# A change to a kernel

A Trainium2 kernel in raw Bass. Each change is traced through the code before it is run; then its result is given, and at the end why.

## The inputs

From the reference program:

~~~python
kernel_name = 'mk_seq_preln_d2_jaxref_r8_48e5ea'
~~~

The reference program's inputs, by name, type and shape:

~~~text
L0_attn_x: float32 [2, 1024, 256]
L0_attn_ln_q_g: float32 [256]
L0_attn_ln_q_b: float32 [256]
L0_attn_Wq: float32 [256, 256]
L0_attn_bq: float32 [256]
L0_attn_ln_kv_g: float32 [256]
L0_attn_ln_kv_b: float32 [256]
L0_attn_Wkv: float32 [256, 512]
L0_attn_bkv: float32 [512]
L0_attn_ln_h_g: float32 [16]
L0_attn_ln_h_b: float32 [16]
L0_attn_Wo: float32 [256, 256]
L0_attn_bo: float32 [256]
L0_ffn_w_router: float32 [64, 256]
L0_ffn_wg: float32 [64, 256, 176]
L0_ffn_wv: float32 [64, 256, 176]
L0_ffn_wo: float32 [64, 176, 256]
L0_ffn_swg: float32 [256, 176]
L0_ffn_swv: float32 [256, 176]
L0_ffn_swo: float32 [176, 256]
L1_attn_w_q_a: float32 [256, 192]
L1_attn_q_a_ln_w: float32 [192]
L1_attn_w_q_b: float32 [192, 3072]
L1_attn_w_kv_a: float32 [256, 128]
L1_attn_kv_a_ln_w: float32 [64]
L1_attn_w_kv_b: float32 [64, 4096]
L1_attn_w_o: float32 [2048, 256]
L1_ffn_W1: float32 [1024, 256]
L1_ffn_W2: float32 [256, 1024]
L1_ffn_W3: float32 [1024, 256]
~~~

## The kernel

This version passes the check below. Parts that the changes do not touch are left out, as marked.

~~~python
from contextlib import ExitStack
import numpy as np
import concourse.bass as bass
from concourse import mybir
ALU = mybir.AluOpType
ACT = mybir.ActivationFunctionType
AX = mybir.AxisListType
F32 = mybir.dt.float32
BF16 = mybir.dt.bfloat16
F32R = mybir.dt.float32r
U32 = mybir.dt.uint32
P = 128
B, S, D = 2, 1024, 256
T = B * S // P
TB = S // P
# ... lines 16 to 27 left out
def tables():
# ... lines 29 to 40 left out
    rope = np.stack([np.concatenate([c, c], 1), np.concatenate([-s, s], 1)], axis=1)
    rope = rope.reshape(TB, P, 2, 64).transpose(1, 0, 2, 3)
# ... lines 43 to 49 left out
class Mem:
    def __init__(self, nc, ctx, suffix=""):
        self.nc, self.ctx, self.suffix, self.sems = nc, ctx, suffix, []
    def sb(self, name, shape, dt=F32):
        return self.ctx.enter_context(self.nc.sbuf_tensor(name + self.suffix, shape, dt))
    def ps(self, name, shape, dt=F32):
        return self.ctx.enter_context(self.nc.psum_tensor(name + self.suffix, shape, dt))
    def sem(self, name):
        self.sems.append(self.nc.alloc_semaphore(name))
        return self.sems[-1]
    def free_semaphores(self):
        self.nc.clear_and_free_semaphores(self.sems)
        self.nc.all_engine_barrier()
def sems(m, prefix, names):
    return {n: m.sem(f"{prefix}_{n}") for n in names.split()}
def layernorm_stats(nc, m, name, x, mean_var, rstd, t0=0, t1=T):
    with ExitStack() as ctx, nc.Block() as block:
        layernorm_stats_in(block, Mem(nc, ctx), m, name, x, mean_var, rstd, t0, t1)
def layernorm_stats_in(block, l, m, name, x, mean_var, rstd, t0=0, t1=T, loaded=None, again=None,
                       taken=None):
# ... lines 70 to 74 left out
    def _(dve):
# ... lines 76 to 80 left out
        for t in range(t0, t1):
            if taken is None:
                dve.wait_ge(d["stats_done"], t - t0 + 1)
            else:
                dve.wait_ge(taken[1], t1 - t0)
            dve.bn_aggr(mean_var[:, t, :], stats[:, t, :]).then_inc(d["aggr_done"], 1)
        dve.wait_ge(d["aggr_done"], t1 - t0)
# ... lines 88 to 90 left out
        dve.reciprocal(rstd[:, t0:t1], std[:, 0, t0:t1]).then_inc(d["rstd_done"], 1)
        if again is not None:
            dve.wait_ge(d["rstd_done"], 1)
            dve.tensor_tensor(again[:, :], var, rstd[:, :], ALU.mult).then_inc(d["half_done"], 1)
            dve.wait_ge(d["half_done"], 1)
            dve.tensor_tensor(again[:, :], again[:, :], rstd[:, :], ALU.mult).then_inc(d["var_done"], 1)
# ... lines 97 to 109 left out
def three_passes(pe, out, terms):
    n = 0
    for a_head, a_rest, b_head, b_rest in terms:
        for a, b in ((a_head, b_head), (a_head, b_rest), (a_rest, b_head)):
            i = pe.matmul(out, a, b, start=n == 0, stop=n == 3 * len(terms) - 1)
            n += 1
    return i
def split_weights(block, m, name, weights):
    headed, resting = m.sem(f"{name}_headed"), m.sem(f"{name}_rest")
    @block.scalar
    def _(act):
        for whole, head, _ in weights:
            for k in range(whole.shape[1]):
                act.activation(head[:, k, :], whole[:, k, :], ACT.Copy).then_inc(headed, 1)
    def rests(eng, of):
        n = 0
        for i, (whole, head, rest) in enumerate(weights):
            for k in range(whole.shape[1]):
                n += 1
                if i == of:
                    eng.wait_ge(headed, n)
                    eng.tensor_tensor(rest[:, k, :], whole[:, k, :], head[:, k, :], ALU.subtract).then_inc(resting, 1)
# ... lines 132 to 242 left out
def l0_project(nc, m, c, x, mean_var, rstd, norm_var, slots, zero, cleared, w_qkv, bias_qkv, g_h, b_h, rot, qT, kT, v, duplicated):
    NH = 2 * H0
    with ExitStack() as ctx:
# ... lines 246 to 285 left out
        with nc.Block() as block:
# ... lines 287 to 292 left out
            def _(dve):
# ... lines 294 to 304 left out
                def normalise(t, u):
                    reuse(dve, xT_done, t, 1)
                    dve.tensor_scalar(xh[:, :], x[:, t, :], mean_var[:, t, 0:1], rstd[:, bass.ds(t, 1)],
                                      ALU.subtract, ALU.mult).then_inc(xh_done, 1)
# ... lines 309 to 336 left out
                def scale(t, u):
# ... lines 338 to 366 left out
            def _(pool):
                def parts(t, u):
                    q, k = stack[:, u, 0:H0, :], stack[:, u, H0:NH, :]
                    def slot(s, i):
# ... lines 371 to 374 left out
                    pool.tensor_tensor(rest[:, :, :], val[:, u], stack[:, u, :, 0:HD], ALU.subtract).then_inc(r1_done, 1)
                    pool.wait_ge(p2_done, t + 1)
                    pool.tensor_tensor(slot(q, 5), rest[:, 0:H0], slot(q, 4), ALU.subtract).then_inc(p3_done, 1)
                    pool.tensor_tensor(slot(k, 2), rest[:, H0:NH], slot(k, 4), ALU.subtract).then_inc(p3_done, 1)
# ... lines 379 to 387 left out
            def _(act):
# ... lines 389 to 392 left out
                def turned_x(t, u):
                    act.wait_ge(xT_done, t + 1)
                    reuse(act, qkv_done, t, 2)
                    act.activation(xhT[:, u, :, :], xT_ps[:, u, 0:DK * P].rearrange("p (k n) -> p k n", k=DK),
                                   ACT.Copy).then_inc(xhT_done, 1)
# ... lines 398 to 412 left out
                def first_part(t, u):
                    act.wait_ge(val_done, t + 1)
                    reuse(act, turned, t, 2, 4)
                    act.activation(stack[:, u, :, 0:HD], val[:, u], ACT.Copy).then_inc(p1_done, 1)
                def more_parts(t, u):
                    act.wait_ge(r1_done, t + 1)
                    act.activation(stack[:, u, :, 4 * HD:5 * HD], rest[:, :, :], ACT.Copy).then_inc(p2_done, 1)
                def evacuate(b, t, u, banks=range(4)):
                    for i in banks:
# ... lines 422 to 424 left out
                        act.activation(dst, turn_ps[0:ROWS0, i], ACT.Copy).then_inc(evacuated, 1)
# ... lines 426 to 504 left out
def l0_attend(nc, m, c, qT, kT, v, att, duplicated):
# ... lines 506 to 514 left out
    with ExitStack() as ctx:
# ... lines 516 to 554 left out
        with nc.Block() as block:
            @block.tensor
            def _(pe):
# ... lines 558 to 603 left out
                def step(g, previous, s, left):
                    rows = rows_of(s, left)
# ... lines 606 to 631 left out
            def _(dve):
# ... lines 633 to 635 left out
                def parts(g, qh):
# ... lines 637 to 645 left out
                    dve.scalar_tensor_tensor(row_rests, row_maxima, -1.0, by_tile[:, 0], ALU.mult,
                                             ALU.subtract).then_inc(r_done, 1)
# ... lines 648 to 650 left out
                    dve.tensor_tensor(by_tile[:, 2], row_rests, by_tile[:, 1], ALU.subtract).then_inc(parts_done, 1)
# ... lines 652 to 680 left out
            def _(act):
                def weight(g, s, j):
# ... lines 683 to 694 left out
                def copy_out(g, qh):
                    act.wait_ge(pv_done, g * 16 + (FREE_W + 8 * qh + 8))
                    act.wait_ge(oT_done, g * 2 + (FREE_T + qh - 1))
                    act.activation(outT[:, qh, :], o_ps[:, :], ACT.Copy).then_inc(o_copied, 1)
# ... lines 699 to 733 left out
def layer0_attention(nc, m, c, a, work, x_dram, loaded, slots, zero, cleared):
    with ExitStack() as ctx:
# ... lines 736 to 741 left out
        mean_var = l.sb("mean_var", [P, T, 2])
        rstd = l.sb("rstd", [P, T])
# ... lines 744 to 747 left out
        qT = l.sb("qT", [P, B, H0, S], BF16)
        kT = l.sb("kT", [P, B, H0, S], BF16)
# ... lines 750 to 755 left out
NE, TOPK, FE = 64, 6, 176
# ... lines 757 to 762 left out
ROWS = OVER0 + NOVER * P
# ... lines 764 to 793 left out
def load_over(eng, a, slots, over_table, i, rows, wgv, wo, sem):
    own = eng.value_load(over_table[0:1, bass.ds(i, 1)], min_val=0, max_val=NE - 1)
    region = slots[OVER0:ROWS, :].rearrange("(e p) d -> e p d", p=P)
    eng.dma_start(rows, region[bass.ds(i, 1)].rearrange("o p d -> (o p) d")).then_inc(sem, 16)
    load_expert(eng, wgv, wo, sem, *(a[f"L0_ffn_w{s}"][bass.ds(own, 1)].rearrange("o r n -> (o r) n") for s in "gvo"))
def moe_experts(nc, m, c, a, slots, wgv, wo, bufs, over_table, over_rows, over_first, over_loaded):
    NG4 = NE // QUAD
    with ExitStack() as ctx:
        l = Mem(nc, ctx)
        rows = l.sb("rows", [P, QUAD, 2, D])
# ... lines 804 to 832 left out
        with nc.Block() as block:
# ... lines 834 to 952 left out
            def _(act):
                def head_up(g, b):
# ... lines 955 to 958 left out
                    act.activation(gv_head[:, b % 2].rearrange("p k n -> p (k n)"),
                                   wgv[:, b % QUAD].rearrange("p k n -> p (k n)"), ACT.Copy).then_inc(d["gv_headed"], 1)
                def head_down(g, b):
# ... lines 962 to 965 left out
                    act.activation(o_head[:, b % QUAD], wo[:, b % QUAD], ACT.Copy).then_inc(d["o_headed"], 1)
                def head_hidden(g, b):
# ... lines 968 to 971 left out
                    act.activation(h_head[:, b], hid[:, b % 2], ACT.Copy).then_inc(d["h_headed"], 1)
                def copy_out(g, b):
# ... lines 974 to 979 left out
                    act.activation(out[:, b % 2], y_ps[:, :, :], ACT.Copy).then_inc(d["y_copied"], 1)
# ... lines 981 to 1002 left out
            def _(dve):
# ... lines 1004 to 1012 left out
                def quad(g):
                    for b in range(QUAD):
# ... lines 1015 to 1025 left out
                        dve.tensor_tensor(h_rest[:, b], hid[:, b % 2], h_head[:, b], ALU.subtract).then_inc(d["h_rested"], 1)
# ... lines 1027 to 1156 left out
H1, DN, DR, DV, R, QLR = 16, 128, 64, 128, 64, 192
QC = QLR // 2
KV = R + DR
RMS_EPS = 1e-6
SM1 = float(DN + DR) ** -0.5
HP = H1 // 2
def moe_stream(nc, m, c, a, att, x_dram, x, slot, weight, over_table, slots, cleared, w_a, w_q, w_o1, kv_gain, rope):
# ... lines 1164 to 1166 left out
    with ExitStack() as ctx:
# ... lines 1168 to 1172 left out
        w_o = l.sb("w_o", [P, DK, D])
        bias_o = l.sb("bias_o", [P, D])
        stats = l.sb("ln2_stats", [P, 2, 6])
        mean_var = l.sb("mean_var2", [P, T, 2])
        eps = l.sb("eps2", [P, 1])
        std = l.sb("std2", [P, T])
        rstd = l.sb("rstd2", [P, T])
# ... lines 1180 to 1218 left out
        at_ps = l.ps("at_ps", [P, 512])
# ... lines 1220 to 1238 left out
        with nc.Block() as block:
            @block.sync
            def _(sp):
                sp.dma_start(w_o[:, :, :], a["L0_attn_Wo"].rearrange("(k p) n -> p k n", p=P)).then_inc(d["o_loaded"], 16)
# ... lines 1243 to 1258 left out
                sp.dma_start(rope[:, :, :, :], a["rope_table"]).then_inc(d["w_loaded"], 16)
# ... lines 1260 to 1267 left out
            def _(pool):
# ... lines 1269 to 1286 left out
                pool.wait_ge(d["scattered"], 16 * T * TOPK)
            @block.tensor
            def _(pe):
                def output(t):
                    if t == 0:
                        pe.wait_ge(d["o_loaded"], 32)
                    pe.wait_ge(d["at_copied"], t + 1)
# ... lines 1294 to 1368 left out
                def shared_up(n):
                    if n == 0:
                        pe.wait_ge(d["s_loaded"], LOADS)
                        pe.wait_ge(d["padded"], 1)
                        pe.wait_ge(d["abs_read"], H1)
                        pe.wait_ge(d["out_read"], H1)
                    reuse(pe, d["hid_done"], n, 1)
                    expert_up(pe, wgv, xT[:, :, n * PAIR:(n + 1) * PAIR], up_ps).then_inc(d["up_done"], 1)
                def shared_down(n, i):
                    pe.wait_ge(d["hid_done"], n + 1)
                    reuse(pe, d["sy_added"], 2 * n + i, 2)
                    if i == 0:
                        pe.wait_ge(d["added"], min(n + CHUNKS_AT + 1, T))
                    else:
                        pe.wait_ge(d["at_copied"], T)
# ... lines 1384 to 1416 left out
            def _(act):
# ... lines 1418 to 1422 left out
                def copy_attended(t):
                    act.wait_ge(d["at_turned"], t + 1)
                    reuse(act, d["y_done"], t, 2)
                    act.activation(attT[:, t % 2], at_ps[:, 0:D].rearrange("p (k n) -> p k n", k=DK), ACT.Copy
                                   ).then_inc(d["at_copied"], 1)
                def copy_x(t):
                    act.wait_ge(d["x_turned"], t + 1)
                    act.activation(xT[:, :, t * P:(t + 1) * P], x_ps[:, 0:D].rearrange("p (k n) -> p k n", k=DK),
                                   ACT.Copy).then_inc(d["x_copied"], 1)
                def copy_logits(t):
                    act.wait_ge(d["log_done"], t + 1)
                    act.activation(logits[:, t, :], l_ps[:, 0:NE], ACT.Copy).then_inc(d["log_copied"], 1)
                def deviation(t):
                    if t == 0:
                        act.wait_ge(d["eps_made"], 1)
                    act.wait_ge(d["aggr_done"], t + 1)
                    act.activation(std[:, t:t + 1], mean_var[:, t, 1:2], ACT.Sqrt, bias=eps[:, 0:1]
                                   ).then_inc(d["std_done"], 1)
                def copy_head(h):
                    act.wait_ge(d["w_turned"], h + 1)
                    reuse(act, d["out_done"], h, 2)
                    act.activation(turned[:, h % 2, :], turn_w, ACT.Copy).then_inc(d["w_copied"], 1)
                def read_head(h):
                    u = h % 2
                    act.wait_ge(d["abs_done"], h + 1)
                    for k in range(2):
                        i = act.activation(w_q[0:QC, k, h, 0:R], abs_w[0:QC, k * R:(k + 1) * R], ACT.Copy,
                                           scale=q_gain[:, k:k + 1])
# ... lines 1451 to 1496 left out
            def _(dve):
                def add_attended(t):
# ... lines 1499 to 1501 left out
                    dve.tensor_tensor(x[:, t, :], x[:, t, :], y_ps[:, 0:D], ALU.add).then_inc(d["added"], 1)
                    dve.wait_ge(d["added"], t + 1)
                    dve.bn_stats(stats[:, t % 2, :], x[:, t, :]).then_inc(d["stats_done"], 1)
                    dve.wait_ge(d["stats_done"], t + 1)
                    dve.bn_aggr(mean_var[:, t, :], stats[:, t % 2, :]).then_inc(d["aggr_done"], 1)
                def normalise(t):
                    dve.wait_ge(d["std_done"], t + 1)
                    dve.reciprocal(rstd[:, t:t + 1], std[:, t:t + 1]).then_inc(d["rstd_done"], 1)
                    dve.wait_ge(d["rstd_done"], t + 1)
# ... lines 1511 to 1526 left out
                def put(t):
# ... lines 1528 to 1547 left out
                    dve.tensor_tensor(jump[:, 1], history[:, t], opened[:, :], ALU.subtract).then_inc(d["jump_done"], 1)
# ... lines 1549 to 1566 left out
                    dve.tensor_copy(slot[:, t, :], slot_f[:, :]).then_inc(d["slot_done"], 1)
# ... lines 1568 to 1576 left out
                def softmax():
                    dve.wait_ge(d["indf_done"], T)
                    dve.tensor_tensor(logits[:, :, :], logits[:, :, :], top[:, :, 0:1].to_broadcast([P, T, NE]), ALU.subtract
                                      ).then_inc(d["shift_done"], 1)
                    dve.tensor_tensor(top_exp[:, :, :], top[:, :, 0:TOPK], top[:, :, 0:1].to_broadcast([P, T, TOPK]),
                                      ALU.subtract).then_inc(d["tsh_done"], 1)
                def weights():
# ... lines 1584 to 1589 left out
                    dve.tensor_tensor(weight[:, :, :], top_exp[:, :, :], einv[:, :].unsqueeze(2).to_broadcast([P, T, TOPK]),
# ... lines 1591 to 1609 left out
                dve.tensor_tensor(upper[:, :], ones[:, :], lower[:, :], ALU.subtract).then_inc(d["upper_made"], 1)
# ... lines 1611 to 1625 left out
                    if 0 <= s - 1 < T:
                        normalise(s - 1)
                    if 0 <= n < T // 2:
                        hidden(n)
                    if n > 0:
                        add_shared(n - 1, 0)
                        add_shared(n - 1, 1)
                    if s == T + 4:
                        softmax()
                        owners()
                weights()
# ... lines 1637 to 1650 stand in the diff
        ms = l.sb("a_ms", [P, 2])
        std = l.sb("a_std", [P, 2])
        stats = l.sb("x_stats", [P, 2, 6])
        var_eps = l.sb("x_vareps", [P, TB])
        x_std = l.sb("x_std", [P, TB])
        inv = l.sb("a_inv", [P, 2])
# ... lines 1657 to 1663 stand in the diff
        ones = q[:, :, :].rearrange("p (t w h) n -> p t w h n", t=TB, w=2)[:, :, :, 0, 0:R]
        x_ps = l.ps("x1_ps", [P, 512])
        a_ps = l.ps("a1_ps", [P, 512])
        at_ps = l.ps("at1_ps", [P, 512])
        q_ps = l.ps("q1_ps", [P, 2, 512])
        t_ps = l.ps("qt1_ps", [P, 2, 512])
        q_v = [q_ps[:, i, :].rearrange("p (h n) -> p h n", h=4) for i in range(2)]
        def combined(n):
            return (n + 1) * TOPK
        def before(eng, used, t, per=1):
            if not isinstance(t, int) or t + n0 > 0:
                eng.wait_ge(used, (t + n0) * per)
        with nc.Block() as block:
            @block.tensor
            def _(pe):
                def turn_x(t):
                    pe.wait_ge(d["xh_done"], t + (n0 + 1))
# ... lines 1681 to 1684 left out
                def project_a(t):
                    pe.wait_ge(d["xhT_done"], t + (n0 + 1))
                    before(pe, d["sq_done"], t, 2)
                    before(pe, d["qa_done"], t)
                    before(pe, d["k_mul_done"], t, 4)
                    for k in range(DK):
                        i = pe.matmul(a_ps[:, 0:QLR + KV], xhT[:, k, :], w_a[:, k, :], start=k == 0, stop=k == DK - 1)
                    i.then_inc(d["a_done"], 1)
                def turn_a(t):
                    pe.wait_ge(d["qa_done"], t + (n0 + 1))
                    pe.wait_ge(d["kf_done"], (t + (n0 + 1)) * 2)
                    before(pe, d["at_copied"], t, 2)
                    for k in range(2):
                        pe.transpose(at_ps[0:QC, k * P:(k + 1) * P], qa[:, k * QC:(k + 1) * QC], c.ident[:, :])
# ... lines 1699 to 1712 stand in the diff
                        pe.wait_ge(d["q_rot"], (t + n0) * 4 + (i + 1))
                        pe.wait_ge(d["q_abs"], (t + n0) * 4 + (i + 1))
                        pe.wait_ge(d["qT_done"], (t + n0) * 4 + (FREE_T + i - 1))
                        for j in range(4):
                            x = pe.transpose(t_ps[:, i % 2, j * P:(j + 1) * P], q[:, 4 * i + j, :], c.ident[:, :])
                        x.then_inc(d["turned"], 1)
                if b == 0:
                    pe.sem_inc(d["turned"], FREE_Q)
                turn_x(0)
                project_a(0)
# ... lines 1723 to 1741 left out
            def _(dve):
                def normalise(t):
                    before(dve, d["xT_done"], t)
                    dve.tensor_scalar(xh[:, :], x[:, t + n0, :], mean_var[:, t + n0, 0:1], rstd[:, bass.ds(t + n0, 1)],
                                      ALU.subtract, ALU.mult).then_inc(d["xh_done"], 1)
                def latents(t):
                    n = t + (n0 + 1)
# ... lines 1749 to 1753 left out
                    k_pe = a_ps[:, QLR + R:QLR + KV]
                    half = DR // 2
                    before(dve, d["at_done"], t)
                    dve.tensor_tensor(kro[:, 0, :], k_pe, rope[:, t, 0, :], ALU.mult).then_inc(d["k_mul_done"], 1)
                    dve.tensor_tensor(kro[:, 1, 0:half], k_pe[:, half:DR], rope[:, t, 1, 0:half], ALU.mult
                                      ).then_inc(d["k_mul_done"], 1)
                    dve.tensor_tensor(kro[:, 1, half:DR], k_pe[:, 0:half], rope[:, t, 1, half:DR], ALU.mult
# ... lines 1761 to 1764 left out
                    dve.tensor_tensor(kf[:, R:KV], kro[:, 0, :], kro[:, 1, :], ALU.add).then_inc(d["kf_done"], 1)
# ... lines 1766 to 1771 left out
                    dve.tensor_tensor(kf[:, 0:R], kf[:, 0:R], kv_gain[:, :], ALU.mult).then_inc(d["kf_done"], 1)
                def rotate(t, combining=False):
                    half = DR // 2
                    for i in range(4):
                        n = (t + n0) * 4 + (i + 1)
                        v = q_v[i % 2]
                        own, oth = q_own[:, i % 2], q_oth[:, i % 2]
                        def table(w, lo, hi):
                            return rope[:, t, w, lo:hi].rearrange("p (o e) -> p o e", o=1).to_broadcast([P, 4, hi - lo])
                        dve.wait_ge(d["q_abs"], n)
                        dve.tensor_tensor(own, v[:, :, R:KV], table(0, 0, DR), ALU.mult).then_inc(d["q_mul"], 1)
                        dve.tensor_tensor(oth[:, :, 0:half], v[:, :, R + half:KV], table(1, 0, half), ALU.mult
# ... lines 1784 to 1788 left out
                        dve.tensor_tensor(q[:, 4 * i:4 * i + 4, R:KV], own, oth, ALU.add).then_inc(d["q_rot"], 1)
                        if combining and t + 3 < TB and i < 3:
                            combine(t + 3, (2 * i, 2 * i + 1))
                if b == 0:
# ... lines 1793 to 1795 left out
                    dve.tensor_copy(lat_head[:, :, R:2 * R], ones[:, :, 0, :]).then_inc(d["ones_done"], 1)
                    dve.tensor_copy(lat_rest[:, :, R:2 * R], ones[:, :, 1, :]).then_inc(d["ones_done"], 1)
                def combine(t, some=range(TOPK)):
                    for j in some:
                        if j == 0:
                            dve.wait_ge(d[f"got{t % RING}"], (t // RING + 1) * TOPK * 16)
                        else:
                            dve.wait_ge(d["added"], t * TOPK + j)
                        dve.scalar_tensor_tensor(x[:, t, :], got[:, t % RING, j, :], weight[:, t, j:j + 1], x[:, t, :],
                                                 ALU.mult, ALU.add).then_inc(d["added"], 1)
                def moments(t):
                    dve.wait_ge(d["added"], combined(t))
                    dve.bn_stats(stats[:, t % 2, :], x[:, t, :]).then_inc(d["stats_done"], 1)
                    dve.wait_ge(d["stats_done"], t + 1)
                    dve.bn_aggr(mean_var[:, t, :], stats[:, t % 2, :]).then_inc(d["aggr_done"], 1)
                    dve.wait_ge(d["aggr_done"], t + 1)
                    dve.tensor_scalar(var_eps[:, t:t + 1], mean_var[:, t, 1:2], LN_EPS, None, ALU.add
                                      ).then_inc(d["x_eps_done"], 1)
                def scale(t):
# ... lines 1815 to 1826 stand in the diff
                    if t + 1 < TB:
                        latents(t + 1)
                    if t + 2 < TB:
                        scale(t + 2)
                        normalise(t + 2)
                    rotate(t, combining=True)
                if late is not None:
                    for t in range(2):
                        combine(t)
                        moments(t)
                        scale(t)
                        normalise(t)
                        if t == 0:
                            latents(0)
                    combine(2)
                    for t in range(TB):
                        combining_step(t)
                else:
# ... lines 1845 to 1850 stand in the diff
                    step(TB - 1)
            @block.scalar
            def _(act):
                def turned_x(t):
                    act.wait_ge(d["xT_done"], t + (n0 + 1))
                    before(act, d["a_done"], t)
                    act.activation(xhT[:, :, :], x_ps[:, 0:D].rearrange("p (k n) -> p k n", k=DK), ACT.Copy
                                   ).then_inc(d["xhT_done"], 1)
                def squares_of(t):
                    n = t + (n0 + 1)
                    act.wait_ge(d["a_done"], n)
# ... lines 1862 to 1868 left out
                def roots_of(t):
                    n = t + (n0 + 1)
                    act.wait_ge(d["eps_done"], n * 2)
                    act.activation(std[:, :], ms[:, :], ACT.Sqrt).then_inc(d["std_done"], 1)
                def turned_a(t):
                    n = t + (n0 + 1)
                    act.wait_ge(d["at_done"], n)
                    before(act, d["q_done"], t, 4)
                    act.activation(qaT[:, :, :], at_ps[0:QC, 0:2 * P].rearrange("p (k n) -> p k n", k=2), ACT.Copy
                                   ).then_inc(d["at_copied"], 1)
                    act.activation(kT[:, bass.ds(t * P, P)], at_ps[:, 2 * P:3 * P], ACT.Copy).then_inc(d["at_copied"], 1)
                def plain_q(t):
                    for i in range(4):
                        n = (t + n0) * 4 + (i + 1)
                        act.wait_ge(d["q_done"], n)
                        act.wait_ge(d["turned"], n)
                        act.activation(q[:, 4 * i:4 * i + 4, 0:R], q_v[i % 2][:, :, 0:R], ACT.Copy
                                       ).then_inc(d["q_abs"], 1)
                def turned_q(t):
                    for i in range(4):
                        act.wait_ge(d["turned"], (t + n0) * 4 + (i + 1 + FREE_Q))
                        act.activation(qT[:, 4 * i:4 * i + 4, bass.ds(t * P, P)],
                                       t_ps[:, i % 2, :].rearrange("p (h n) -> p h n", h=4), ACT.Copy
                                       ).then_inc(d["qT_done"], 1)
                def root(t):
                    if late is not None:
# ... lines 1895 to 1906 stand in the diff
                def step(t):
                    if not isinstance(t, int) or t + 1 < TB:
                        squares_of(t + 1)
                    if not isinstance(t, int) or t > 0:
                        turned_q(t - 1)
                    if not isinstance(t, int) or t + 1 < TB:
                        roots_of(t + 1)
                    if not isinstance(t, int) or t + 2 < TB:
                        root(t + 2)
                    plain_q(t)
# ... lines 1917 to 1924 left out
                step(TB - 1)
                turned_q(TB - 1)
            @block.gpsimd
            def _(pool):
                def fetch(t):
                    if t >= RING:
                        pool.wait_ge(d["added"], combined(t - RING))
                    for j in range(TOPK):
                        pool.indirect_dma_start(got[:, t % RING, j, :], None, slots, bass.IndirectOffsetOnAxis(
                            ap=slot[:, t, j:j + 1], axis=0)).then_inc(d[f"got{t % RING}"], 16)
# ... lines 1935 to 1940 stand in the diff
                    pool.tensor_copy(lat_head[:, t, 0:R], kf[:, 0:R]).then_inc(d["vh_done"], 1)
                    pool.wait_ge(d["vh_done"], t + (n0 + 1))
                    pool.tensor_tensor(lat_rest[:, t, 0:R], kf[:, 0:R], lat_head[:, t, 0:R], ALU.subtract
                                       ).then_inc(d["v_done"], 1)
                    if late is not None and t + 3 < TB:
                        fetch(t + 3)
def l1_attend(nc, m, c, d, b, qT, kT, lat_head, lat_rest, oT, w, parted, staged, scale, sums_dram, shiftT, x, w_o,
              mean_var, rstd, later=None, taken=None, preload=None):
    LAG = 3
    ROWS = [(qt, k0, min(512, (qt + 1) * P - k0)) for qt in range(TB) for k0 in range(0, (qt + 1) * P, 512)]
# ... lines 1951 to 1955 left out
    h0, p0 = H1 * b, HP * b
    FREE_S, FREE_W, FREE_O, FREE_M = 3, 3, 2, 2
    FREE_R = 3
    SUMS = 2 * S // P
    ADDED = TB * TOPK
    if later is not None:
        slot, weight, slots, got = later
    with ExitStack() as ctx:
        l = Mem(nc, ctx, f"_{b}")
# ... lines 1965 to 1967 left out
        k_head, k_rest = l.sb("k_head", [P, S], F32R), l.sb("k_rest", [P, S], F32R)
# ... lines 1969 to 1973 left out
        sums, inverse = parted[:, 0:SUMS], parted[:, SUMS:2 * SUMS]
        q_top = qT[:, :, :].bitcast(BF16).rearrange("p h (n e) -> p h n e", e=2)[:, :, :, 1]
        k_first = kT.bitcast(BF16).rearrange("p (n e) -> p n e", e=2)[:, :, 1]
        k_top = k_head[:, :].bitcast(BF16).rearrange("p (n e) -> p n e", e=2)[:, :, 1]
        with nc.Block() as block:
            @block.sync
            def _(sp):
                def move(h, u, pair, qh):
                    sp.wait_ge(d["o_read"], (h + h0) * 2 + (FREE_O + qh + 1))
                    sp.dma_start(oT[R * u:R * u + R, pair, qh * 512:qh * 512 + 512], staged[0:R, qh, :]
                                 ).then_inc(d[f"moved{qh}"], 16)
                    sp.dma_start(sums_dram[0:1, u, qh, :], staged[R:R + 1, qh, :]
                                 ).then_inc(d[f"moved{qh}"], 16)
                def gather(pair):
# ... lines 1988 to 1991 left out
                    sp.dma_start(sums, sums_dram[0].rearrange("u h (j e) -> (u h j) e", e=SUMS)
                                 ).then_inc(d["sums_loaded"], 16)
                def spread(pair):
# ... lines 1995 to 1997 left out
                    sp.dma_start(sums_dram[1].rearrange("u h (j e) -> (u h j) e", e=SUMS), inverse
# ... lines 1999 to 2024 left out
            def _(pe):
# ... lines 2026 to 2041 left out
                def scores(h, u_h, s, ahead):
# ... lines 2043 to 2046 left out
                    if kt == 0:
                        pe.wait_ge(d["q_rest_done"], (h + h0) * 2 + (qh + 1))
# ... lines 2049 to 2060 left out
                def outputs(h, s):
                    qh, kt, c0 = COLS[s]
                    pe.wait_ge(d["w_rest_done"], (h + h0) * NC + (FREE_R + s + 1))
# ... lines 2064 to 2069 left out
                def head(h, u, ahead, behind=True):
                    for s in range(NC):
                        if s == 0:
                            pe.wait_ge(d["k_rest_done"], 2 * b + 2)
# ... lines 2074 to 2095 left out
            def _(dve):
# ... lines 2097 to 2107 left out
                def evacuate(h, qh):
# ... lines 2109 to 2112 left out
                    dve.tensor_copy(staged[:, qh, :], o_ps[:, qh, :]).then_inc(d["o_read"], 1)
# ... lines 2114 to 2119 left out
                def normalise(pair):
                    n = pair + p0
                    dve.wait_ge(d["inv_loaded"], n * 32 + 32)
                    dve.tensor_tensor(oT[:, pair, :], oT[:, pair, :], scale[:, :], ALU.mult).then_inc(d["scaled"], 1)
                def query_rest(h, qh):
                    n = (h + h0) * 2 + (qh + 1)
                    dve.wait_ge(d["q_head_done"], n)
                    dve.tensor_tensor(q_rest[:, qh, :], qT[:, h, qh * 512:qh * 512 + 512], q_head[:, qh, :], ALU.subtract
                                      ).then_inc(d["q_rest_done"], 1)
                def combine(pair, j):
                    n = pair * TOPK + j
                    dve.wait_ge(d[f"late{j % 3}"], pair * 32 + (16 * (j // 3) + 16))
                    dve.wait_ge(d["added"], n + ADDED)
                    t = pair + TB
                    row = x[:, bass.ds(t, 1), :].rearrange("p o n -> p (o n)")
                    dve.scalar_tensor_tensor(row, got[:, j % 3, :], weight[:, bass.ds(t, 1), j], row, ALU.mult, ALU.add
                                             ).then_inc(d["added"], 1)
# ... lines 2137 to 2166 left out
                for n in range(2):
                    dve.wait_ge(d["k_head_done"], 2 * b + n + 1)
                    half = slice(n * 512, (n + 1) * 512)
                    dve.tensor_tensor(k_rest[:, half], kT[:, half], k_head[:, half], ALU.subtract
                                      ).then_inc(d["k_rest_done"], 1)
                    query_rest(0, n)
                dve.wait_ge(d["k_rest_done"], 2 * b + 2)
# ... lines 2174 to 2186 left out
            def _(act):
                def weights(h, s):
                    qh, kt, c0 = COLS[s]
                    act.wait_ge(d["s_done"], (h + h0) * NC + (s + 1))
                    act.wait_ge(d["w_rest_done"], (h + h0) * NC + (FREE_R + s - 2))
# ... lines 2192 to 2195 left out
                    act.activation(w_head[:, s % 3, c0:512], w[:, s % 3, c0:512], ACT.Copy
                                   ).then_inc(d["w_head_done"], 1)
                def query_head(h, qh):
                    if not (isinstance(h, int) and h + h0 == 0):
                        act.wait_ge(d["s_done"], (h + h0) * NC + (LAST[qh] + 1 - NC))
                    act.activation(q_head[:, qh, :], qT[:, h, qh * 512:qh * 512 + 512], ACT.Copy
                                   ).then_inc(d["q_head_done"], 1)
# ... lines 2203 to 2217 left out
                for n in range(2):
                    half = slice(n * 512, (n + 1) * 512)
                    act.activation(k_head[:, half], kT[:, half], ACT.Copy).then_inc(d["k_head_done"], 1)
# ... lines 2221 to 2228 left out
            def _(pool):
                def rest(h, s):
                    qh, kt, c0 = COLS[s]
                    pool.wait_ge(d["pv_done"], (h + h0) * NC + (FREE_W + s - 2))
                    pool.wait_ge(d["w_head_done"], (h + h0) * NC + (s + 1))
                    pool.tensor_tensor(w_rest[:, s % 3, c0:512], w[:, s % 3, c0:512], w_head[:, s % 3, c0:512],
                                       ALU.subtract).then_inc(d["w_rest_done"], 1)
                if b == 0:
                    pool.sem_inc(d["w_rest_done"], FREE_R)
                def fetch(h, i):
                    n = h * 3 + i
                    if n >= 3:
                        pool.wait_ge(d["added"], ADDED + n - 2)
                    pool.indirect_dma_start(got[:, i, :], None, slots, bass.IndirectOffsetOnAxis(
                        ap=slot[:, TB + n // TOPK, n % TOPK:n % TOPK + 1], axis=0)).then_inc(d[f"late{i}"], 16)
                if later is not None:
                    for h in range(H1):
# ... lines 2246 to 2249 left out
                else:
                    with pool.Fori(0, H1) as h:
                        for s in range(NC):
                            rest(h, s)
            if taken is None:
                @block.vector
                def _(dve):
                    dve.wait_ge(d["added"], T * TOPK)
                layernorm_stats_in(block, l, m, "ln3b", x, mean_var, rstd, t0=TB, t1=T)
            banks = [m_ps[:, 0], m_ps[:, 1], s_ps[:, 0], s_ps[:, 1], s_ps[:, 2]]
            y = [banks[t % len(banks)][:, 0:D] for t in range(TB)]
            l1_output(block, d, b, oT, w_o, x, y, ((h0 + H1) * NR + FREE_M, (h0 + H1) * NC + FREE_S), taken)
def l1_output(block, d, b, oT, w_o, x, y, free, taken=None):
    OPEN = 5
    n0, p0 = TB * b, HP * b
    @block.tensor
    def _(pe):
        def product(t, p):
            return pe.matmul(y[t], oT[:, p, t * P:(t + 1) * P], w_o[:, p, :], start=p == 0, stop=p == HP - 1)
        pe.wait_ge(d["scaled"], p0 + HP - 1)
        pe.wait_ge(d["max_done"], free[0])
        for t in range(OPEN):
            if t == 2:
                pe.wait_ge(d["w_done"], free[1])
            for p in range(HP - 1):
                product(t, p)
        pe.wait_ge(d["scaled"], p0 + HP)
        for t in range(OPEN):
            product(t, HP - 1).then_inc(d["y_done"], 1)
        for t in range(OPEN, TB):
            pe.wait_ge(d["y_added"], t + n0 - OPEN + 1)
            for p in range(HP):
                i = product(t, p)
            i.then_inc(d["y_done"], 1)
    @block.vector
    def _(dve):
        for t in range(TB):
            dve.wait_ge(d["y_done"], t + n0 + 1)
            dve.tensor_tensor(x[:, t + n0, :], x[:, t + n0, :], y[t], ALU.add).then_inc(d["y_added"], 1)
            if taken is not None:
                stats, stats_done = taken
                dve.bn_stats(stats[:, t, :], x[:, t, :]).then_inc(stats_done, 1)
                dve.wait_ge(d["y_added"], t + n0 + 1)
                dve.bn_stats(stats[:, t + n0, :], x[:, t + n0, :]).then_inc(stats_done, 1)
# ... lines 2294 to 2306 stand in the diff
    kT = scratch[:, 4 * 512:6 * 512]
    staged = scratch[:, 4 * 512:6 * 512].rearrange("p (u n) -> p u n", u=2)
    shiftT = scratch[:, 6 * 512:8 * 512].bitcast(BF16).rearrange("p (u n) -> p u n", u=2)
    with ExitStack() as ctx:
        l = Mem(nc, ctx)
        mean_var = l.sb("mean_var3", [P, T, 2])
        rstd = l.sb("rstd3", [P, T])
        lat_head, lat_rest = l.sb("lat_head", [P, TB, 2 * R], F32R), l.sb("lat_rest", [P, TB, 2 * R], F32R)
        qT = l.sb("qT1", [P, H1, S])
# ... lines 2316 to 2328 stand in the diff
def ffn_weights(block, nc, m, c, a, raw, up_loaded, w_up, w_down):
    with ExitStack() as ctx:
        l = Mem(nc, ctx)
        raw2 = l.sb("w2_raw", [P, DK, F1])
        had = l.sb("hadamard", [P, P])
        w2T = l.sb("w2T", [P, FK, D])
        fly = l.sb("fly", [P, 2, FK, D])
        turn_ps = l.ps("wf_turn_ps", [P, 4, 512])
        had_ps = l.ps("wf_had_ps", [P, 2, 512])
        d = sems(m, "wf", "loaded turned copied had_done had_copied stage")
# ... lines 2339 to 2368 left out
        def _(act):
            n = 0
            for w in range(2):
                for f in range(FK):
                    act.wait_ge(d["turned"], n + 1)
                    act.activation(w_up[:, w, :, f * P:(f + 1) * P],
                                   turn_ps[:, n % 4, 0:D].rearrange("p (k n) -> p k n", k=DK), ACT.Copy
                                   ).then_inc(d["copied"], 1)
                    n += 1
            for f in range(FK):
                act.wait_ge(d["turned"], n + 1)
                act.activation(w2T[:, f, :], turn_ps[:, n % 4, 0:D], ACT.Copy).then_inc(d["copied"], 1)
# ... lines 2381 to 2400 left out
def layer1_ffn(nc, m, c, a, x, mean_var, rstd, w_up, w_down, y_dram, stored):
    CH = 512 // P
    NCH = T // CH
    with ExitStack() as ctx:
# ... lines 2405 to 2426 left out
        with nc.Block() as block:
# ... lines 2428 to 2480 left out
            def _(act):
                def turned(ch):
                    for k in range(DK):
                        act.wait_ge(d["x_turned"], ch * DK + (k + 1))
                        act.activation(x_head[:, k, :], x_ps[:, k, :], ACT.Copy).then_inc(d["x_copied"], 1)
                def hidden_head(ch, f):
# ... lines 2487 to 2489 left out
                    act.activation(hid_head[:, f, :], hid[:, f % 4, :], ACT.Copy).then_inc(d["hid_head_done"], 1)
# ... lines 2491 to 2508 left out
            def _(dve):
                def normalise(ch):
                    for t in range(CH):
# ... lines 2512 to 2514 left out
                        dve.tensor_scalar(xh[:, t, :], x[:, i, :], mean_var[:, i, 0:1], rstd[:, bass.ds(i, 1)],
                                          ALU.subtract, ALU.mult).then_inc(d["xh_done"], 1)
# ... lines 2517 to 2558 left out
def transformer(nc, a, out):
    with ExitStack() as ctx:
        m = Mem(nc, ctx)
        c = Consts(m)
        work = m.sb("work", [P, T, D])
        loaded = [m.sem(f"x_loaded{i}") for i in range(4)]
        x_dram = a["L0_attn_x"].rearrange("b (t p) d -> p (b t) d", p=P)
        with nc.Block() as block:
            @block.sync
            def _(sp):
                for i in range(4):
                    sp.dma_start(work[:, 4 * i:4 * i + 4, :], x_dram[:, 4 * i:4 * i + 4, :]
# ... lines 2571 to 2573 left out
        slots = nc.dram_tensor("slots", [ROWS, D], F32, kind="Internal").ap()
        cleared = m.sem("cleared")
        layer = Mem(nc, ctx)
        att = layer0_attention(nc, layer, c, a, work, x_dram, loaded, slots, zero, cleared)
        layer.free_semaphores()
        x = m.sb("x", [P, T, D])
        l1_weight = l1_weight_buffers(m)
        next_layer = Mem(nc, ctx)
        slot, weight = m.sb("slot", [P, T, TOPK], U32), m.sb("weight", [P, T, TOPK])
        layer = Mem(nc, ctx)
        layer0_moe(nc, layer, c, a, att, x_dram, x, slot, weight, slots, cleared, l1_weight)
        layer.free_semaphores()
        w_down = m.sb("w_down", [P, FK, D])
# ... lines 2587 to 2593 stand in the diff
            taken = Mem(nc, ctx2).sb("ln4_stats", [P, T, 6]), next_layer.sem("ln4_taken")
            raw = l1_weight[1][:, :, :, :].rearrange("p k h n -> p (k h n)").rearrange("p (w f n) -> p w f n", w=2, f=FK)
            up_loaded = next_layer.sem("wf_up_loaded")
            def load_up(sp):
# ... lines 2598 to 2604 stand in the diff
                layernorm_stats_in(block, Mem(nc, ctx3), next_layer, "ln4", x, mean_var, rstd, taken=taken)
            layer.free_semaphores()
        stored = m.sem("stored")
        y_dram = out.rearrange("b (t p) d -> p (b t) d", p=P)
        layer = Mem(nc, ctx)
        layer1_ffn(nc, layer, c, a, x, mean_var, rstd, w_up, w_down, y_dram, stored)
        layer.free_semaphores()
        with nc.Block() as block:
            @block.sync
            def _(sp):
                sp.wait_ge(stored, 16 * (T // 4))
# ... lines 2616 to 2627 left out
def kernel(**inputs):
# ... lines 2629 to 2636 left out
    for name, a in given.items():
        arrays[f"in_{name}_dram"] = a
        args[name] = nc.dram_tensor(f"in_{name}_dram", a.shape, _mybir.dt.from_np(a.dtype), kind="ExternalInput").ap()
    outs = [nc.dram_tensor(f"out_{i}_dram", shape, _mybir.dt.from_np(_np.dtype(dtype)), kind="ExternalOutput").ap()
            for i, (shape, dtype) in enumerate(_OUTS)]
# ... lines 2642 to 2644 left out
~~~

## The check

Each version is built for the chip and then run in the instruction-level simulator with its race detector on. The run must end, and the outputs must be finite and agree with the reference within bounds. A version can fail by a data race, a semaphore race, a deadlock, NaN or inf, wrong values, a read of memory that it has not written, or a refusal by the build. The simulator fills memory that was never written with NaN and refuses most reads of bytes that still belong to an earlier tile.

## Change 1, to the kernel above

~~~diff
--- before.py
+++ after.py
@@ -1637,14 +1637,17 @@
                 dve.wait_ge(d["row_done"], 1)
                 dve.tensor_copy(over_table[0:1, 0:NOVER], at_ps[0:1, 0:NOVER])
                 dve.tensor_copy(over_table[0:1, NOVER:NOVER + 1], count[0:1, (T - 1) % 2, NE - 1:NE])
-def l1_project(nc, m, c, d, b, x, mean_var, rstd, w_a, w_q, kv_gain, rope, qT, kT, lat_head, lat_rest, shiftT, late=None):
+def l1_project(nc, m, c, d, b, x, mean_var, rstd, w_a, w_q, kv_gain, rope, qT, kT, lat_head, lat_rest, shiftT, late=None,
+               split=False):
     n0 = TB * b
     if late is not None:
-        slot, weight, slots, got = late
-        RING = got.shape[1]
+        slot, weight, slots = late
+        RING = 5
     FREE_T, FREE_Q = 2, 4
     with ExitStack() as ctx:
         l = Mem(nc, ctx, f"_{b}")
+        if late is not None:
+            got = l.sb("got_rows", [P, RING, TOPK, D])
         xh = l.sb("xh1", [P, D])
         xhT = l.sb("xhT1", [P, DK, P])
         squares = l.sb("a_squares", [P, QLR])
@@ -1657,7 +1660,10 @@
         qa = l.sb("qa", [P, QLR])
         kf = l.sb("kf", [P, KV])
         kro = l.sb("k_rot", [P, 2, DR])
-        qaT = l.sb("qaT", [QC, 2, P])
+        qaT = l.sb("qaT", [QC, 2, P], F32R if split else F32)
+        if split:
+            wq_head, wq_rest = l.sb("wq_head", [P, 2, H1, KV], F32R), l.sb("wq_rest", [P, 2, H1, KV], F32R)
+            qaT_rest = l.sb("qaT_rest", [QC, 2, P], F32R)
         q_own = l.sb("q_own", [P, 2, 4, DR])
         q_oth = l.sb("q_oth", [P, 2, 4, DR])
         q = l.sb("q_tok", [P, H1, KV])
@@ -1699,14 +1705,25 @@
                     pe.transpose(at_ps[:, 2 * P:3 * P], kf[:, :], c.ident[:, :]).then_inc(d["at_done"], 1)
                 def project_q(t):
                     pe.wait_ge(d["at_copied"], (t + (n0 + 1)) * 2)
+                    if split:
+                        pe.wait_ge(d["qa_rest_done"], t + 1)
                     for i in range(4):
                         if not (isinstance(t, int) and t + n0 == 0 and i < 2):
                             pe.wait_ge(d["q_abs"], (t + n0) * 4 + (i - 1))
                             pe.wait_ge(d["q_mul"], (t + n0) * 12 + 3 * (i - 1))
-                        for k in range(2):
-                            x = pe.matmul(q_ps[:, i % 2, :], qaT[:, k, :],
-                                          w_q[0:QC, k, 4 * i:4 * i + 4, :].rearrange("p h n -> p (h n)"),
-                                          start=k == 0, stop=k == 1)
+                        if not split:
+                            for k in range(2):
+                                x = pe.matmul(q_ps[:, i % 2, :], qaT[:, k, :],
+                                              w_q[0:QC, k, 4 * i:4 * i + 4, :].rearrange("p h n -> p (h n)"),
+                                              start=k == 0, stop=k == 1)
+                        else:
+                            if isinstance(t, int) and t == 0:
+                                pe.wait_ge(d["wq_rest_done"], i + 1)
+                            x = three_passes(pe, q_ps[:, i % 2, :], [
+                                (qaT[:, k, :], qaT_rest[:, k, :],
+                                 wq_head[0:QC, k, 4 * i:4 * i + 4, :].rearrange("p h n -> p (h n)"),
+                                 wq_rest[0:QC, k, 4 * i:4 * i + 4, :].rearrange("p h n -> p (h n)"))
+                                for k in range(2)])
                         x.then_inc(d["q_done"], 1)
                 def turn_q(t):
                     for i in range(4):
@@ -1815,12 +1832,21 @@
                     dve.wait_ge(d["x_std_done"], t + 1)
                     dve.reciprocal(rstd[:, t:t + 1], x_std[:, t:t + 1]).then_inc(d["rstd_done"], 1)
                     dve.wait_ge(d["rstd_done"], t + 1)
+                def latents_rest(t):
+                    if split:
+                        dve.wait_ge(d["at_copied"], (t + (n0 + 1)) * 2)
+                        if not isinstance(t, int) or t > 0:
+                            dve.wait_ge(d["q_done"], (t + n0) * 4)
+                        dve.tensor_tensor(qaT_rest[:, :, :], at_ps[0:QC, 0:2 * P].rearrange("p (k n) -> p k n", k=2),
+                                          qaT[:, :, :], ALU.subtract).then_inc(d["qa_rest_done"], 1)
                 def step(t):
                     if not isinstance(t, int) or t + 2 < TB:
                         normalise(t + 2)
                     if not isinstance(t, int) or t + 1 < TB:
                         latents(t + 1)
                     rotate(t)
+                    if not isinstance(t, int) or t + 1 < TB:
+                        latents_rest(t + 1)
                 def combining_step(t):
                     if t + 2 < TB:
                         moments(t + 2)
@@ -1845,6 +1871,7 @@
                     normalise(0)
                     latents(0)
                     normalise(1)
+                    latents_rest(0)
                     with dve.Fori(0, TB - 2) as t:
                         step(t)
                     step(TB - 2)
@@ -1895,12 +1922,20 @@
                         act.wait_ge(d["x_eps_done"], t + 1)
                         act.activation(x_std[:, bass.ds(t, 1)], var_eps[:, bass.ds(t, 1)], ACT.Sqrt
                                        ).then_inc(d["x_std_done"], 1)
+                def weights_head(i):
+                    if split:
+                        act.activation(wq_head[0:QC, :, 4 * i:4 * i + 4, :], w_q[0:QC, :, 4 * i:4 * i + 4, :], ACT.Copy
+                                       ).then_inc(d["wq_head_done"], 1)
                 if b == 0:
                     act.sem_inc(d["qT_done"], FREE_T)
                 root(0)
+                weights_head(0)
                 turned_x(0)
+                weights_head(1)
                 squares_of(0)
+                weights_head(2)
                 roots_of(0)
+                weights_head(3)
                 root(1)
                 turned_x(1)
                 turned_a(0)
@@ -1935,6 +1970,12 @@
                 if late is not None:
                     for t in range(3):
                         fetch(t)
+                if split:
+                    for i in range(4):
+                        pool.wait_ge(d["wq_head_done"], i + 1)
+                        pool.tensor_tensor(wq_rest[0:QC, :, 4 * i:4 * i + 4, :], w_q[0:QC, :, 4 * i:4 * i + 4, :],
+                                           wq_head[0:QC, :, 4 * i:4 * i + 4, :], ALU.subtract
+                                           ).then_inc(d["wq_rest_done"], 1)
                 pool.wait_ge(d["ones_done"], 2)
                 for t in range(TB):
                     pool.wait_ge(d["kf_done"], (t + (n0 + 1)) * 2)
@@ -2294,13 +2335,9 @@
 def l1_weight_buffers(m):
     return (m.sb("w_a", [P, DK, QLR + KV]), m.sb("w_q", [P, 2, H1, KV]), m.sb("w_o1", [P, HP, D]),
             m.sb("kv_gain", [P, R]), m.sb("rope", [P, TB, 2, DR]))
-def layer1_attention(nc, m, c, a, work, x, w_a, w_q, w_o, kv_gain, rope, oT, scale, spare, late, taken, preload):
+def layer1_attention(nc, m, c, a, work, x, w_a, w_q, w_o, kv_gain, rope, scale, spare, late, taken, preload):
     sums_dram = nc.dram_tensor("l1_inverse", [2, 2, 2, 512], F32, kind="Internal").ap()
-    if late is not None:
-        rows = oT[:, :, :].rearrange("p h n -> p (h n)")[:, 0:5 * TOPK * D].rearrange("p (r j n) -> p r j n", r=5,
-                                                                                       j=TOPK)
-        slot, weight, slots = late
-        late = (*late, rows)
+    slot, weight, slots = late
     scratch = work[:, :, :].rearrange("p t d -> p (t d)")
     w = scratch[:, 0:3 * 512].rearrange("p (n c) -> p n c", n=3)
     parted = scratch[:, 3 * 512:4 * 512]
@@ -2316,13 +2353,15 @@
         d = sems(m, "l1", "xh_done xT_done xhT_done a_done sq_done eps_done std_done inv_done k_mul_done kf_done qa_done "
                  "at_done at_copied q_done q_abs q_mul q_rot turned qT_done v_done ones_done max_done m_done parts_done "
                  "shT_done sh_copied w_done s_done pv_done o_read inv2_done sums_loaded moved0 moved1 inv_stored inv_loaded scaled preset y_done y_added one_done "
-                 "got0 got1 got2 got3 got4 late0 late1 late2 added stats_done aggr_done x_eps_done x_std_done rstd_done vh_done k_head_done k_rest_done q_head_done q_rest_done w_head_done w_rest_done")
+                 "wq_head_done wq_rest_done qa_rest_done got0 got1 got2 got3 got4 late0 late1 late2 added stats_done aggr_done x_eps_done x_std_done rstd_done vh_done k_head_done k_rest_done q_head_done q_rest_done w_head_done w_rest_done")
         for b in range(B):
             l1_project(nc, m, c, d, b, x, mean_var, rstd, w_a, w_q, kv_gain, rope, qT, kT, lat_head, lat_rest,
-                       shiftT, late if b == 0 else None)
-            l1_attend(nc, m, c, d, b, qT, kT, lat_head, lat_rest, oT, w, parted, staged, scale, sums_dram,
-                      shiftT, x, w_o, mean_var, rstd, (slot, weight, slots, spare) if b == 0 else None,
-                      taken if b == B - 1 else None, preload if b == B - 1 else None)
+                       shiftT, late if b == 0 else None, b == 1)
+            with ExitStack() as ctx_b:
+                oT = Mem(nc, ctx_b).sb(f"oT_{b}", [P, HP, S])
+                l1_attend(nc, m, c, d, b, qT, kT, lat_head, lat_rest, oT, w, parted, staged, scale, sums_dram,
+                          shiftT, x, w_o, mean_var, rstd, (slot, weight, slots, spare) if b == 0 else None,
+                          taken if b == B - 1 else None, preload if b == B - 1 else None)
     return d
 F1 = 1024
 FK = F1 // P
@@ -2587,7 +2626,6 @@
         mean_var = m.sb("mean_var4", [P, T, 2])
         rstd = m.sb("rstd4", [P, T])
         with ExitStack() as ctx2:
-            oT = Mem(nc, ctx2).sb("oT", [P, HP, S])
             layer = Mem(nc, ctx)
             late = (slot, weight, slots)
             scale = w_down[:, :, :].rearrange("p f n -> p (f n)")[:, 0:S]
@@ -2598,7 +2636,7 @@
                 for i, n in enumerate(("W1", "W3")):
                     sp.dma_start(raw[:, i, :, :], a[f"L1_ffn_{n}"].rearrange("(f p) n -> p f n", p=P)
                                  ).then_inc(up_loaded, 16)
-            layer1_attention(nc, layer, c, a, work, x, *l1_weight, oT, scale, w_down[:, 4:7, :], late, taken, load_up)
+            layer1_attention(nc, layer, c, a, work, x, *l1_weight, scale, w_down[:, 4:7, :], late, taken, load_up)
             w_up = work[:, :, :].rearrange("p t d -> p (t d)").rearrange("p (w k n) -> p w k n", w=2, k=DK)
             with ExitStack() as ctx3, nc.Block() as block:
                 ffn_weights(block, nc, next_layer, c, a, raw, up_loaded, w_up, w_down)
~~~

### Trace

1. The hunks in order.
- `l1_project` signature: gains `split`; `late` becomes a triple; `RING = 5`; `got` becomes a local tile `[P, 5, TOPK, D]`.
- Locals: `qaT` is F32R if split; new `wq_head`, `wq_rest` `[P, 2, 16, 128]` and `qaT_rest` `[96, 2, 128]`, all F32R.
- PE `project_q`: waits on `qa_rest_done` and `wq_rest_done`; six matmuls per bank of `q_ps` instead of two.
- DVE: new `latents_rest`, reading the `at_ps` bank and `qaT`, called in `step` and before the loop.
- ACT: four `weights_head` copies. Pool: four subtractions into `wq_rest`.
- `layer1_attention`: the `oT` argument goes, `late` is unpacked unconditionally, three semaphores are added, `split` is `b == 1`, and `oT_{b}` is allocated around each `l1_attend`. `transformer` drops its `oT`.

2. Tile `got`. It was a view of `oT` covering 5·6·256 floats = 30720 B; now it is a tile of that size. `fetch` writes `got[:, t % RING, j, :]`; `combine` waits `got{t % RING}` at `(t // RING + 1) * TOPK * 16`: t=0 gives 96, t=4 gives 96 on `got4`, t=5 gives 192 on `got0`. Slot reuse waits `added` at `combined(t - RING)`: t=5 waits 6, t=7 waits 18. The combines cover t = 0..7, so all 48 fetches are waited for before the tile ends. The `b == 1` call has `late` None and neither creates nor uses it. Closed.

3. Tile `oT` per batch. Does anything need `oT` to outlive `l1_attend`? Its writer `move`, scaler `normalise` and reader `l1_output` all lie inside that call. `oT[R * u:R * u + R, pair, ...]` with u = 0, 1 and R = 64 fills 128 partitions, and PE waits `scaled` at `p0 + HP`. The counts are absolute, as before, and never relied on the bytes carrying from b=0 to b=1. `scaled` follows `inv_loaded`, on a path through the gathered, moved sums. The remaining lines of that chain are left out and unchanged. Nothing is stranded.

4. Space. The old `oT` took 8·1024·4 = 32768 B throughout. In project 0 it is replaced by 30720 B. In project 1 it is replaced by 2·16384 + 1024 = 33792 B, which is 1024 B more. Is that a new peak? Attend keeps 32768 B for `oT` and has printed locals `k_head`, `k_rest` (8 KiB), plus query and weight head/rest tiles. `q_head` and `q_rest` are indexed `[:, qh, :]` by 512 and `w_head`, `w_rest` by three slots of 512, so at four bytes about 28 KiB. The project's printed locals are led by `q_tok` at 8 KiB, `q_own` and `q_oth` at 2 KiB each, and about 7 KiB more. Attend remains larger by several KiB, and its demand does not grow. No refusal for space is indicated.

5. Operand legality. `qaT` is written by ACT from PSUM as F32R. `qaT_rest` is a DVE subtraction with one PSUM and one SBUF input, inside the rule of at most one PSUM tensor input in the Trainium skill's PSUM page. Pool's operands `wq_rest`, `w_q`, `wq_head` are all SBUF. Both matmul operands are F32R in all three passes, K = 96, output 4·128 = 512 fp32, one bank. `three_passes` starts at n=0 and stops at n=5 for two terms. The unsplit b=0 keeps F32 against F32. Legal.

6. Weight chain. ACT increments `wq_head_done` after copy i; Pool waits `i + 1`, subtracts and increments `wq_rest_done`; PE waits `i + 1` under `isinstance(t, int) and t == 0`. Is PE's first trip an integer? PE's driving lines are left out. The guard `not (isinstance(t, int) and t + n0 == 0 and i < 2)` exists to skip waits for -1 at b=0, which only works if t=0 is peeled there; ACT's `t > 0` test also suggests a peeled first step. The printed lines point to an integer. Both tiles are written on partitions 0:QC and read on the same partitions. `w_q` is overwritten by the preload only in attend of b=1, after this block. Order through `wq_rest_done` also covers `wq_head`.

7. `qaT` and `qaT_rest` reuse. For t=1 ACT overwrites `qaT` after `before(act, d["q_done"], t, 4)`: q_done ≥ 36. That means project_q(0) finished, which waited `qa_rest_done` ≥ 1, so DVE had finished reading `qaT`. DVE rewrites `qaT_rest` for t=1 after q_done ≥ (1+8)·4 = 36; for t=7, ≥ 60. At t=0 no earlier reader exists in this block. `qa_rest_done` starts at zero because only b=1 uses it, so `t + 1` is right.

8. The `at_ps` bank. `latents_rest(t)` waits at_copied ≥ (t+9)·2, after both ACT reads, so DVE and ACT do not meet. Can PE's `turn_a(t+1)` overwrite it too early? Its old wait on `at_copied` covers ACT only. But it also waits `kf_done` at (t+10)·2 and `qa_done` at t+10, raised by `latents(t+1)`. DVE issues `latents_rest(0)` before the loop, then `latents(1)` in step 0; `latents_rest(1)` ends step 0 and `latents(2)` follows in step 1. The last pair is `latents_rest(6)` at the end of step 5 and `latents(7)` in step 6. The skill's tensor page gives DVE a strict FIFO, and the vector page says the next op does not start until the pipe empties, apart from unheld starts that it models.

9. Supplementing step 8: the explicit edge is `qa_rest_done`, waited by PE in `project_q(t)`. If `project_q(t)` stands before `turn_a(t+1)` on PE, that wait closes the question outright. PE's order is left out. The other engines fit it: the next ACT `turned_a` needs project_q(t) complete. Also, `latents(t+1)` contains several multiplications with their own waits before its final `kf_done`, so the read has ended well before the release.

10. Deadlock. DVE blocks in `latents_rest(0)` on at_copied ≥ 18. ACT reaches `turned_a(0)` after `turned_x(1)`, which needs `normalise(1)`, issued before the block; PE's `turn_a(0)` needs only `latents(0)`. In step t, `latents_rest(t+1)` needs ACT's `turned_a(t+1)`, hence q_done for project_q(t), hence q_abs of ACT's plain_q(t) and q_mul of rotate(t). `rotate(t)` precedes it on DVE. project_q(t+1) needs `qa_rest_done` t+2, issued before rotate(t+1). Step 6 issues `latents_rest(7)`; step 7 issues none. Pool's four subtractions need only ACT's early copies, so they cannot block `v_done`. No cycle is found.

11. Semaphores and values. Each new semaphore has one incrementing engine and one waiting engine. The sum head·head + head·rest + rest·head loses only the rest·rest product, so the product stays close to the fp32 one.

12. Weighing. No fault is established. The residual risks are PE's unseen driver: a peeled t=0 and the order of `turn_a`. The riskiest access is the new DVE read of `at_ps`; `pe.wait_ge(d["kf_done"], (t + (n0 + 1)) * 2)`, helped by `pe.wait_ge(d["qa_rest_done"], t + 1)`, closes it. The forecast is a pass.

Verdict before the run: it passes the check (chance of passing: 77 in 100).

### Result

The version passed the check. It also gave the right result on a Trainium2 chip.

## Why change 1 passed

A near version failed with a data race:

~~~text
PsumBankConflict: PSUM bank conflict (core 0): DVE READ(at1_ps_1) and the earlier Activation READ(at1_ps_1) both use PSUM bank 2, partitions 0-31, and nothing orders them: the earlier instruction is Activation instruction #1858 and engine DVE is only synchronized with Activation instructions through #1857.
Prior Instruction I-15476 : ACT Activation out=[dt.float32@work_set+2048:[[4096, 128], [1, 128]]] in=[dt.float32@at1_ps_1_set+256:[[512, 128], [1, 128]], 0, 1, 0] func=ActivationFunctionType.Copy  update:S[l1_at_copied]++1
[cut]
~~~

From that version to this one:

~~~diff
--- before.py
+++ after.py
@@ -1835,5 +1835,5 @@
                 def latents_rest(t):
                     if split:
-                        dve.wait_ge(d["at_copied"], (t + n0) * 2 + 1)
+                        dve.wait_ge(d["at_copied"], (t + (n0 + 1)) * 2)
                         if not isinstance(t, int) or t > 0:
                             dve.wait_ge(d["q_done"], (t + n0) * 4)
~~~

The easiest place to break is the new DVE read of `at_ps` in `latents_rest`. In `turned_a`, ACT reads that bank twice: `at_ps[0:QC, 0:2 * P]` into `qaT`, then `at_ps[:, 2 * P:3 * P]` into `kT`. Each copy raises `at_copied` by 1. DVE needs only the `qaT` copy for its data, but the bank stays busy until the `kT` copy ends.

The passing line waits `(t + (n0 + 1)) * 2`. With n0 = 8 and t = 0 that is 18, so both copies are done. The near version waited `(t + n0) * 2 + 1`, which is 17, the first copy only. The message fits: the earlier ACT instruction reads `at1_ps_1_set+256`, which is column 2·P, and writes `work_set+2048`, the start of `kT`. DVE was synchronized through #1857, while the `kT` copy is #1858.

The deciding rule is stated by the message and by the Trainium skill's PSUM page: two engines may not access one bank and 32-partition quadrant at once, reads against reads included, even at disjoint columns.

On the PE side, `qa_rest_done` in `project_q` and `kf_done` in `turn_a` stand between the DVE read and the next transposes; PE's driving order is left out.

The trace in hindsight. Step 8 decided it: "after both ACT reads, so DVE and ACT do not meet" is the very condition the near version lacked, with (t+9)·2 equal to 18 at t = 0, though the step spent one sentence on it. Step 12 then named the PE side as the closing line. Step 6 inferred a peeled integer t=0 and step 9 supposed PE's order, both resting on left-out driver lines; step 4's space total rested partly on unseen tiles. The simulator pass settles that the build had space and that its checker found no race or deadlock in this schedule; the separate chip run gave the right result.

To carry over. When a second engine is given a read of a PSUM bank, count every other access to that bank × quadrant, including copies of other columns, and make the wait cover the last of them rather than only the one that supplies the data.
